# A change to a kernel

A Trainium2 kernel in raw Bass. Each change is traced through the code before it is run; then its result is given, and at the end why.

## The inputs

From the reference program:

~~~python
kernel_name = 'mk_decoder_postln_d1_seqx_r8_873c4c'
~~~

The reference program's inputs, by name, type and shape:

~~~text
x: float32 [16, 64, 256]
ctx_2048: float32 [16, 64, 256]
L0_attn_w_qc: float32 [256, 128]
L0_attn_w_qup: float32 [128, 2048]
L0_attn_w_kv_b: float32 [256, 128]
L0_attn_w_z_b: float32 [256, 128]
L0_attn_bias_b: float32 [32, 128]
L0_attn_w_k: float32 [256, 128]
L0_attn_w_v: float32 [256, 128]
L0_attn_wi_kv: float32 [256, 64]
L0_attn_wi_z: float32 [256, 64]
L0_attn_bias_i: float32 [32, 64]
L0_attn_w_dq: float32 [256, 64]
L0_attn_w_iuq: float32 [64, 256]
L0_attn_w_w: float32 [256, 4]
L0_attn_q_norm_w: float32 [128]
L0_attn_k_norm_w: float32 [128]
L0_attn_sink_logit: float32 [16]
L0_attn_group_w: float32 [4, 512, 64]
L0_attn_final_w: float32 [256, 256]
L0_xattn_decay: float32 [1, 16, 1]
L0_ffn_gate_w: float32 [8, 256]
L0_ffn_w1: float32 [8, 352, 256]
L0_ffn_w2: float32 [8, 256, 176]
L0_ffn_shared_gate_up_w: float32 [1408, 256]
L0_ffn_shared_down_w: float32 [256, 704]
L0_ffn_shared_gate_w: float32 [1, 256]
~~~

## The kernel

This version passes the check below. Parts that the changes do not touch are left out, as marked.

~~~python
from contextlib import ExitStack
import concourse.bass as bass
from concourse import mybir
F32 = mybir.dt.float32
F32R = mybir.dt.float32r
BF16 = mybir.dt.bfloat16
U32 = mybir.dt.uint32
ALU = mybir.AluOpType
ACT = mybir.ActivationFunctionType
AX_X = mybir.AxisListType.X
P = 128
BATCH, SEQ, HID = 16, 64, 256
TOK = BATCH * SEQ
TILES = TOK // P
KH = HID // P
HEADS, D, ROT = 16, 128, 64
HALF = HEADS // 2
UNITS = 2 * TILES
GROUPS, GDIM = 4, 64
BLK = 32
EXPERTS, I_MOE, I_SH = 8, 176, 704
MOE_ROWS = EXPERTS * I_MOE
FT = -(-(MOE_ROWS + I_SH) // P)
GATES = EXPERTS + 1
CHUNK = 512
TPC = CHUNK // P
LAG = 2
WB = 4
# ... lines 29 to 31 left out
def build(nc, x, xT, ctxT, w_qc, w_qup, w_kv, w_z, biasT, w_k, w_v, knw, qnw, sink, gw, fw, decay,
          gates, wffn, cosT, sinT, mask, ident, late, sel, iota, out):
    with ExitStack() as ctx:
# ... lines 35 to 38 left out
        def sem(name):
            return ctx.enter_context(nc.semaphore(name))
        ps_q = psum("ps_q", [P, 1024])
        ps_t = psum("ps_t", [P, 1024])
        ps_s = psum("ps_s", [P, 1024])
        ps_p = psum("ps_p", [P, 512])
        ps_o = psum("ps_o", [P, 512])
# ... lines 46 to 67 left out
        id_sb = sb("id_sb", [P, P])
# ... lines 69 to 71 left out
        sel_sb = sb("sel_sb", [3 * GATES, FT * P], BF16)
# ... lines 73 to 103 left out
        sg_sb = sb("sg_sb", [BATCH, HID])
        sgT = sb("sgT", [P, KH, BATCH])
        sgf = sb("sgf", [BATCH, HID])
# ... lines 107 to 109 left out
        r1 = sb("r1", [P, TILES, HID])
# ... lines 111 to 121 left out
        x1p = sb("x1p", [P, 2, HID])
        x1 = sb("x1", [P, 2, HID])
        x2p = sb("x2p", [P, 2, HID])
        x2 = sb("x2", [P, 2, HID])
# ... lines 126 to 131 left out
        x2T = ctx_sb
        x2T_hi = sb("x2T_hi", [P, KH, TOK], F32R)
        x2T_lo = sb("x2T_lo", [P, KH, TOK], F32R)
        lgT = sb("lgT", [GATES, CHUNK])
        lg = sb("lg", [P, TPC, GATES])
        lmax = sb("lmax", [P, TPC])
        ex = sb("ex", [P, TPC, GATES])
        top = sb("top", [P, TPC, 8])
        topi = sb("topi", [P, TPC, 8], U32)
        topf = sb("topf", [P, TPC, 2])
        pick = sb("pick", [P, 2, TPC, EXPERTS])
        den = sb("den", [P, TPC])
        cw = sb("cw", [P, TPC, GATES])
        cres = sb("cres", [P, 2, TPC, GATES])
        cparts = sb("cparts", [P, TPC, 3, GATES], BF16)
        cT = z_sb[0:3 * GATES].rearrange("p b m -> p (b m)").bitcast(BF16).rearrange("p (c n) -> p c n", c=2)
        w_raw = w_raws[:].rearrange("p (b n) -> p b n", b=WB)
        w_hi = whi_buf[:].rearrange("p (b n) -> p b n", b=WB)
        w_lo = wlo_buf[:].rearrange("p (b n) -> p b n", b=WB)
        act_g = q_a[:].rearrange("p u h d -> p u (h d)")
        act_c = q_b[:].rearrange("p u h d -> p u (h d)")
        h_sb = s_sb[:].rearrange("p u h j -> p u (h j)")
# ... lines 154 to 160 stand in the diff
        y_out = qs[:].rearrange("p u h d -> p (u h d)").rearrange("p (t n) -> p t n", n=HID)
        ld = {n: sem("ld_" + n) for n in ("wqc", "wk", "wv", "wc", "gw", "fw", "x", "norm", "rope",
                                           "mask", "id", "ctx", "decay", "late", "gates", "route", "bias")}
        ld_xT = [sem("ld_xT0"), sem("ld_xT1")]
        ld_wqup = [sem("ld_wqup0"), sem("ld_wqup1")]
        ld_w = [sem(f"ld_w{i}") for i in range(WB)]
        s_const, s_table = sem("s_const"), sem("s_table")
        s_qc_mm, s_v_mm, s_k_mm, s_c_mm = sem("s_qc_mm"), sem("s_v_mm"), sem("s_k_mm"), sem("s_c_mm")
        s_qc_hi, s_qc_lo, s_v_hi, s_v_lo = sem("s_qc_hi"), sem("s_qc_lo"), sem("s_v_hi"), sem("s_v_lo")
        s_wqup_hi, s_gw_hi, s_gw_lo = sem("s_wqup_hi"), sem("s_gw_hi"), sem("s_gw_lo")
        s_k_sq, s_k_ss, s_k_r, s_k_dve, s_k_t, s_kT = (sem("s_k_sq"), sem("s_k_ss"), sem("s_k_r"), sem("s_k_dve"),
                                                      sem("s_k_t"), sem("s_kT"))
        s_z, s_z_exp, s_c_act, s_skv_r, s_skv_mm = (sem("s_z"), sem("s_z_exp"), sem("s_c_act"),
                                                   sem("s_skv_r"), sem("s_skv_mm"))
        s_skv = sem("s_skv")
        s_kvx, s_scan, s_r_t, s_r1 = sem("s_kvx"), sem("s_scan"), sem("s_r_t"), sem("s_r1")
        s_q_mm, s_qs, s_q_sq, s_rope, s_q_ss, s_q_r = (sem("s_q_mm"), sem("s_qs"), sem("s_q_sq"), sem("s_rope"),
                                                      sem("s_q_ss"), sem("s_q_r"))
        s_rot, s_qT_t, s_qT, s_s_mm, s_s1, s_mask, s_max, s_sub = (sem("s_rot"), sem("s_qT_t"), sem("s_qT"),
                                                                  sem("s_s_mm"), sem("s_s1"), sem("s_mask"),
                                                                  sem("s_max"), sem("s_sub"))
        s_exp, s_l, s_norm, s_pT_t, s_pT, s_pv = (sem("s_exp"), sem("s_l"), sem("s_norm"), sem("s_pT_t"),
                                                 sem("s_pT"), sem("s_pv"))
        s_vg_mm, s_vg_tok = sem("s_vg_mm"), sem("s_vg_tok")
        s_vg = [sem("s_vg0"), sem("s_vg1")]
        s_oT, s_fin = sem("s_oT"), sem("s_fin")
        s_x1p, s_ln1, s_rs1, s_ln2, s_rs2, s_x2, s_x2_t, s_x2T, s_x2hi, s_x2lo = (
            sem("s_x1p"), sem("s_ln1"), sem("s_rs1"), sem("s_ln2"), sem("s_rs2"), sem("s_x2"), sem("s_x2_t"),
            sem("s_x2T"), sem("s_x2hi"), sem("s_x2lo"))
        s_lnc = sem("s_lnc")
        s_wqup_lo0, s_wqup_lo1 = sem("s_wqup_lo0"), sem("s_wqup_lo1")
        s_first, s_idb = sem("s_first"), sem("s_idb")
        s_pool, s_scan_in, s_skv_ss, s_mx, s_l0 = (sem("s_pool"), sem("s_scan_in"), sem("s_skv_ss"), sem("s_mx"),
                                                  sem("s_l0"))
        s_lg_mm, s_lgT, s_lg_t, s_lg, s_lsub, s_lexp, s_rt, s_cw, s_c_t, s_cT = (
            sem("s_lg_mm"), sem("s_lgT"), sem("s_lg_t"), sem("s_lg"), sem("s_lsub"), sem("s_lexp"), sem("s_rt"),
            sem("s_cw"), sem("s_c_t"), sem("s_cT"))
        s_whi, s_wlo, s_g_mm, s_u_mm, s_cb, s_silu, s_gc, s_h, s_hhi, s_hlo, s_dn = (
# ... lines 199 to 212 stand in the diff
            def load(dst, src, s):
                sp.dma_start(dst, src).then_inc(s, 16)
            def store(t):
                sp.wait_ge(s_yo, t + 1)
                sp.dma_start(out[tok(t)], y_out[:, t]).then_inc(s_st, 16)
            load(wqc_sb[:], w_qc.rearrange("(k p) n -> p k n", p=P), ld["wqc"])
            for c in range(2):
                cols = slice(c * 512, (c + 1) * 512)
                load(xT_sb[:, :, cols], xT[:, cols].rearrange("(k p) n -> p k n", p=P), ld_xT[c])
            load(wk_sb[:], w_k.rearrange("(k p) n -> p k n", p=P), ld["wk"])
            for i in range(2):
                load(wqup_sb[:, i * 1024:(i + 1) * 1024], w_qup[:, i * 1024:(i + 1) * 1024], ld_wqup[i])
            load(wv_sb[:], w_v.rearrange("(k p) n -> p k n", p=P), ld["wv"])
            load(wkv_sb[:], w_kv.rearrange("(k p) n -> p k n", p=P), ld["wc"])
            load(wz_sb[:], w_z.rearrange("(k p) n -> p k n", p=P), ld["wc"])
            load(ctx_sb[:], ctxT.rearrange("(k p) n -> p k n", p=P), ld["ctx"])
            load(gw_sb[:], gw.rearrange("p (a h o) -> p a h o", a=2, h=HALF), ld["gw"])
            load(fw_sb[:], fw.rearrange("(k p) n -> p k n", p=P), ld["fw"])
            load(x_sb[:], x.rearrange("(t p) n -> p t n", p=P), ld["x"])
            load(late_sb[:], late, ld["late"])
# ... lines 233 to 238 stand in the diff
                    sp.wait_ge(s_pv, 2 * (t - 1))
                for b in range(2):
# ... lines 241 to 254 stand in the diff
                store(t)
            sp.wait_ge(s_st, 16 * TILES)
        @block.scalar
        def _(act):
            def load(dst, src, s):
                act.dma_start(dst, src).then_inc(s, 16)
            load(decay_sb[:], decay, ld["decay"])
            load(id_sb[:], ident, ld["id"])
            load(cos_sb[:], cosT, ld["rope"])
            load(sin_sb[:], sinT, ld["rope"])
            load(knw_sb[:], knw, ld["norm"])
            load(qnw_sb[:], qnw, ld["norm"])
            load(mask_sb[:], mask, ld["mask"])
            load(sink_sb[:], sink, ld["mask"])
            load(bias_sb[:], biasT, ld["bias"])
            def wqup_half(i):
                cols = slice(i * 1024, (i + 1) * 1024)
                act.wait_ge(ld_wqup[i], 16)
                nc.scalar.copy(wqup_hi[:, cols], wqup_sb[:, cols]).then_inc(s_wqup_hi, 1)
# ... lines 274 to 277 left out
            nc.scalar.copy(qc_hi[:], ps_q[:]).then_inc(s_qc_hi, 1)
            wqup_half(1)
            act.wait_ge(ld["id"], 16)
            nc.scalar.copy(idb_sb[:], id_sb[:]).then_inc(s_idb, 1)
            act.wait_ge(s_k_mm, 1)
            act.wait_ge(s_table, 1)
            for t in range(TILES):
                if t >= 2:
                    act.wait_ge(s_k_ss, t - 1)
                nc.scalar.activation(junk[:, t % 2], ps_s[:, t * D:(t + 1) * D], ACT.Square,
                                     accum_out=k_ss[:, t:t + 1]).then_inc(s_k_ss, 1)
            def evac_q(u):
# ... lines 290 to 292 left out
                nc.scalar.copy(qs[:, u % 2], ps_q[:].rearrange("p (h d) -> p h d", d=D)).then_inc(s_qs, 1)
            def square_q(u):
                if u >= 2:
                    act.wait_ge(s_q_r, u - 1)
                for h in range(HALF):
                    c = TILES + HALF * u + h
                    act.wait_ge(s_k_ss if c < TILES + 2 else s_q_ss, c - 1 if c < TILES + 2 else c - 1 - TILES)
                    nc.scalar.activation(junk[:, c % 2], ps_q[:, h * D:(h + 1) * D], ACT.Square,
                                         accum_out=q_ss[:, u % 2, h:h + 1]).then_inc(s_q_ss, 1)
            def evac_qT(u):
# ... lines 303 to 305 left out
                nc.scalar.copy(qT[:, u % 2], ps_t[:]).then_inc(s_qT, 1)
            def evac_r(i):
                k, half = i // 2, i % 2
                act.wait_ge(s_r_t, i + 1)
                nc.scalar.activation(r1[:, half * 4:half * 4 + 4, k * P:(k + 1) * P],
                                     ps_p[:].rearrange("p (t d) -> p t d", d=P), ACT.Identity,
# ... lines 312 to 316 left out
            def evac_pT(u):
# ... lines 318 to 320 left out
                nc.scalar.copy(pT[:, u % 2], ps_p[:]).then_inc(s_pT, 1)
            def evac_vg(t):
# ... lines 323 to 325 left out
                nc.scalar.copy(vg_tok[:, t % 2], ps_t[:].rearrange("p (a h o) -> p a h o", a=2, o=GDIM)) \
                    .then_inc(s_vg_tok, 1)
            def evac_x2(t, ps):
                act.wait_ge(s_x2_t, t + 1)
                src = ps[:, 0:HID].rearrange("p (k n) -> p k n", k=KH)
                nc.scalar.copy(x2T[:, :, tok(t)], src).then_inc(s_x2T, 1)
                nc.scalar.copy(x2T_hi[:, :, tok(t)], src).then_inc(s_x2hi, 1)
            def route_copy(c, ps):
                act.wait_ge(s_lg_mm, c + 1)
                if c:
                    act.wait_ge(s_lg_t, c)
                nc.scalar.copy(lgT[:], ps[0:GATES, :]).then_inc(s_lgT, 1)
            def route_exp(c):
                act.wait_ge(s_lsub, c + 1)
                nc.scalar.activation(ex[:], lg[:], ACT.Exp).then_inc(s_lexp, 1)
# ... lines 341 to 346 stand in the diff
            nc.scalar.copy(v_hi[:], ps_t[:]).then_inc(s_v_hi, 1)
            act.wait_ge(ld["gw"], 16)
            nc.scalar.copy(gw_hi[:], gw_sb[:]).then_inc(s_gw_hi, 1)
            evac_qT(0)
            act.wait_ge(s_k_t, 1)
            nc.scalar.copy(kT[:], ps_s[:]).then_inc(s_kT, 1)
# ... lines 353 to 356 left out
            for n in range(UNITS):
                if 0 < n < UNITS - 1:
                    evac_q(n + 1)
                if n >= LAG:
                    evac_pT(n - LAG)
                if n:
                    evac_qT(n)
                if n == 13:
                    route_copy(0, ps_p)
# ... lines 366 to 368 left out
                    route_exp(0)
                if n >= 6 and n % 2 == 0:
                    evac_x2((n - 6) // 2, ps_p)
                if n == 0:
                    evac_q(1)
                if n + 1 < UNITS:
# ... lines 375 to 391 stand in the diff
                if j >= 2:
                    act.wait_ge(s_gc, j - 1)
                if j == 1:
                    evac_pT(UNITS - 1)
# ... lines 396 to 407 stand in the diff
                    route_copy(1, ps_o)
                if j == 11:
                    route_exp(1)
                if j == 15:
                    route_cT(1, ps_o)
        @block.tensor
        def _(pe):
            mm = nc.tensor.matmul
            def three(dst, w, a, first_, last_):
                (wh, wl), (ah, al) = w, a
                mm(dst, wh, ah, start=first_, stop=False)
                mm(dst, wl, ah, start=False, stop=False)
                return mm(dst, wh, al, start=False, stop=last_)
            pe.wait_ge(s_first, 1)
            for i in range(2):
                mm(ps_o[:], first_sb[:, 0:P], first_sb[:, 0:512], start=True, stop=True)
            pe.wait_ge(ld["wqc"], 16)
            for c in range(2):
                pe.wait_ge(ld_xT[c], 16)
                for k in range(KH):
                    i = mm(ps_q[:, c * 512:(c + 1) * 512], wqc_sb[:, k], xT_sb[:, k, c * 512:(c + 1) * 512],
# ... lines 429 to 431 left out
            for t in range(TILES):
                for k in range(KH):
                    i = mm(ps_s[:, tok(t)], xT_sb[:, k, tok(t)], wk_sb[:, k], start=k == 0, stop=k == KH - 1)
            i.then_inc(s_k_mm, 1)
            def values():
                pe.wait_ge(ld["wv"], 16)
                for c in range(2):
                    for k in range(KH):
                        i = mm(ps_t[:, c * 512:(c + 1) * 512], wv_sb[:, k], xT_sb[:, k, c * 512:(c + 1) * 512],
                               start=k == 0, stop=k == KH - 1)
                i.then_inc(s_v_mm, 1)
            def compress():
                pe.wait_ge(ld["wc"], 32)
                for w, ps in ((wz_sb, ps_o), (wkv_sb, ps_p)):
                    for k in range(KH):
                        blk = xT_sb[:, k].rearrange("p (b s) -> p b s", s=SEQ)[:, :, 0:BLK]
                        i = mm(ps[:], w[:, k], blk, start=k == 0, stop=k == KH - 1)
                    i.then_inc(s_c_mm, 1)
            def keys_turn():
                pe.wait_ge(ld["id"], 16)
                pe.wait_ge(s_k_dve, 7)
                for t in range(TILES):
                    i = nc.tensor.transpose(ps_s[:, tok(t)], k_n[:, t], id_sb[:])
                i.then_inc(s_k_t, 1)
            def scan_turn(i):
# ... lines 457 to 462 left out
                for t in range(4):
                    j = nc.tensor.transpose(ps_p[:, tok(t)], rT[:, k, tok(half * 4 + t)], id_sb[:])
# ... lines 465 to 485 left out
            def q_mm(u):
                t, hf = u // 2, u % 2
                pe.wait_ge(s_wqup_hi, hf + 1)
                pe.wait_ge((s_wqup_lo0, s_wqup_lo1)[hf], 1)
# ... lines 490 to 495 left out
                for c in range(2):
                    cols = slice(hf * 1024 + c * 512, hf * 1024 + (c + 1) * 512)
# ... lines 498 to 500 left out
            def q_turn(u):
# ... lines 502 to 504 left out
                if u >= 1:
                    pe.wait_ge(s_qT, u)
# ... lines 507 to 512 left out
            def scores(u):
                pe.wait_ge(s_qT, u + 1)
# ... lines 515 to 527 left out
            def p_turn(u):
                if u == 0:
                    pe.wait_ge(s_r1, 4)
                pe.wait_ge(s_norm, u + 1)
                for p in range(4):
                    i = nc.tensor.transpose(ps_p[:, p * P:(p + 1) * P],
                                            s_sb[:, u % 2, 2 * p:2 * p + 2].rearrange("p a j -> p (a j)"), id_sb[:])
                i.then_inc(s_pT_t, 1)
            def pv(u):
                t, hf = u // 2, u % 2
                pe.wait_ge(s_pT, u + 1)
                if u == 0:
                    pe.wait_ge(s_r1, 4)
                    pe.wait_ge(s_const, 1)
                if hf == 0:
                    pe.wait_ge(s_vg[t % 2], 64 * (t // 2 + 1))
                    if t:
                        pe.wait_ge(s_x1p, t)
                for g in range(2):
                    for p in range(2):
                        i = mm(ps_o[:, (2 * hf + g) * P:(2 * hf + g + 1) * P], vg[:, t % 2, 4 * hf + 2 * g + p].rearrange("p b o -> p (b o)"),
                               pT[:, u % 2, (2 * g + p) * P:(2 * g + p + 1) * P], start=p == 0, stop=p == 1)
                i.then_inc(s_pv, 1)
            def vg_mm(t):
                pe.wait_ge(s_qT, 2 * t + 1)
# ... lines 553 to 555 left out
                for a in range(2):
                    cols = (gw_hi[:, a], gw_lo[:, a])
                    i = three(ps_t[:, a * 512:(a + 1) * 512], (v_hi[:, tok(t)], v_lo[:, tok(t)]), cols, True, True)
                i.then_inc(s_vg_mm, 1)
            def final(t):
                pe.wait_ge(s_oT, 4 * (t + 1))
                for k in range(KH):
                    mm(ps_o[:, 0:HID], oT[:, t % 2, k], fw_sb[:, k], start=k == 0, stop=False)
                if t == 0:
                    pe.wait_ge(ld["late"], 16)
                mm(ps_o[:, 0:HID], late_sb[:, tok(t)], sgf[:], start=False, stop=True).then_inc(s_fin, 1)
            def x2_turn(t, ps):
                pe.wait_ge(s_x2, t + 1)
                for k in range(KH):
                    i = nc.tensor.transpose(ps[:, k * P:(k + 1) * P], x2[:, t % 2, k * P:(k + 1) * P], id_sb[:])
                i.then_inc(s_x2_t, 1)
            def logits(c, ps):
                pe.wait_ge(s_x2T, TPC * (c + 1))
                for k in range(KH):
                    i = mm(ps[0:GATES, :], gates_sb[:, k], x2T[:, k, c * CHUNK:(c + 1) * CHUNK],
                           start=k == 0, stop=k == KH - 1)
                i.then_inc(s_lg_mm, 1)
            def logits_turn(c, ps):
                pe.wait_ge(s_lgT, c + 1)
                for t in range(TPC):
                    i = nc.tensor.transpose(ps[:, t * GATES:(t + 1) * GATES], lgT[:, tok(t)],
                                            id_sb[0:GATES, 0:GATES])
                i.then_inc(s_lg_t, 1)
            def weights_turn(c, ps):
                pe.wait_ge(s_cw, c + 1)
                for t in range(TPC):
                    i = nc.tensor.transpose(ps[:].bitcast(BF16)[0:3 * GATES, tok(t)],
                                            cparts[:, t].rearrange("p a g -> p (a g)"), idb_sb[:])
                i.then_inc(s_c_t, 1)
# ... lines 590 to 595 left out
            for n in range(UNITS):
                if 0 < n < UNITS - 1:
                    q_mm(n + 1)
                if n >= 4 and n % 2 == 0:
                    final((n - 4) // 2)
                if n == 2:
                    block_step(4)
                if n >= LAG:
# ... lines 604 to 607 left out
                    p_turn(n - LAG)
                if n:
                    q_turn(n)
                if n == 13:
                    pe.wait_ge(s_pT, n - 1)
                    pe.wait_ge(ld["gates"], 16)
                    logits(0, ps_p)
                if n >= LAG:
                    pv(n - LAG)
                if n >= 6 and n % 2 == 0:
                    x2_turn((n - 6) // 2, ps_p)
                if n % 2 == 0:
                    vg_mm(n // 2)
                scores(n)
                if n == 13:
                    logits_turn(0, ps_p)
                if n < 2:
                    scan_turn(2 * n)
# ... lines 626 to 641 stand in the diff
                    pe.wait_ge(s_x2lo, TPC)
                if j == FT:
                    pe.wait_ge(s_x2lo, TILES)
# ... lines 645 to 666 stand in the diff
                pe.wait_ge(s_hlo, j + 1)
# ... lines 668 to 699 stand in the diff
                if j in X2_LATE:
                    pe.wait_ge(s_x1p, TILES)
                    pe.wait_ge(s_x2hi, X2_LATE[j])
                    x2_turn(X2_LATE[j], ps_o)
                if j == 8:
                    pe.wait_ge(s_x2hi, 8)
                    logits(1, ps_o)
                if j == 9:
                    logits_turn(1, ps_o)
                if j == 15:
# ... lines 710 to 716 stand in the diff
        def _(pool):
            cnt = [0]
            def link(i):
                cnt[0] += 1
                i.then_inc(s_pool, 1)
                pool.wait_ge(s_pool, cnt[0])
            def power(dst, src, scale, eps, rows=P):
                link(nc.gpsimd.tensor_scalar(dst, src, scale, eps, ALU.mult, ALU.add))
                return nc.gpsimd.tensor_tensor(dst, dst, nhalf[0:rows, 0:dst.shape[-1]], ALU.pow)
# ... lines 726 to 733 left out
            pool.wait_ge(s_wqup_hi, 2)
            nc.gpsimd.tensor_tensor(wqup_lo[:, 1024:2048], wqup_sb[:, 1024:2048],
                                    wqup_hi[:, 1024:2048].bitcast(F32), ALU.subtract).then_inc(s_wqup_lo1, 1)
            pool.wait_ge(s_k_ss, TILES)
# ... lines 738 to 743 left out
            def rot(u):
                pool.wait_ge(s_rope, u + 1)
                nc.gpsimd.tensor_tensor(qs[:, u % 2, :, 0:ROT], q_a[:, u % 2], q_b[:, u % 2], ALU.add) \
                    .then_inc(s_rot, 1)
            def sub_max(u):
                hs = slice((u % 2) * HALF, (u % 2 + 1) * HALF)
# ... lines 750 to 759 left out
                    .then_inc(s_norm, 1)
            def ln_power(rs, mv, t, wait, done):
                pool.wait_ge(wait, t + 1)
                link(nc.gpsimd.tensor_scalar(rs[:, t % 2:t % 2 + 1], mv[:, t % 2, 1:2], 1.0, LN_EPS,
                                             ALU.mult, ALU.add))
                nc.gpsimd.tensor_tensor(rs[:, t % 2:t % 2 + 1], rs[:, t % 2:t % 2 + 1], nhalf[:, 0:1], ALU.pow) \
# ... lines 766 to 772 stand in the diff
            nc.gpsimd.tensor_tensor(gw_lo[:], gw_sb[:], gw_hi[:].bitcast(F32), ALU.subtract).then_inc(s_gw_lo, 1)
            for n in range(UNITS):
                r_q(n)
                if n >= 1:
                    sub_max(n - 1)
                if n >= 5 and n % 2 == 1:
                    ln_power(rs2, mv2, (n - 5) // 2, s_ln2, s_rs2)
                if n >= 4 and n % 2 == 0:
                    ln_power(rs1, mv1, (n - 4) // 2, s_ln1, s_rs1)
                if n + 1 < UNITS:
# ... lines 783 to 794 stand in the diff
                if j >= 1 and j + WB - 2 < NIT:
                    low_w(j + WB - 2)
                for k, power_, rs, mv, a, b in ((0, 6, rs1, mv1, s_ln1, s_rs1), (1, 6, rs2, mv2, s_ln2, s_rs2),
                                                (3, 7, rs1, mv1, s_ln1, s_rs1), (4, 7, rs2, mv2, s_ln2, s_rs2)):
                    if j == k:
                        ln_power(rs, mv, power_, a, b)
                if FT + 2 <= j < FT + 2 + TPC:
                    ln_power(rs3, mv3, j - FT - 2, s_ln3, s_rs3)
            for t in range(TPC):
                ln_power(rs3, mv3, TPC + t, s_ln3, s_rs3)
        @block.vector
        def _(dve):
            tt = nc.vector.tensor_tensor
            dve.wait_ge(s_wqup_hi, 1)
            tt(wqup_lo[:, 0:1024], wqup_sb[:, 0:1024], wqup_hi[:, 0:1024].bitcast(F32), ALU.subtract) \
                .then_inc(s_wqup_lo0, 1)
            dve.wait_ge(s_qc_hi, 1)
            tt(qc_lo[:], ps_q[:], qc_hi[:].bitcast(F32), ALU.subtract).then_inc(s_qc_lo, 1)
            def scan(k):
# ... lines 814 to 816 left out
                nc.vector.tensor_tensor_scan(rT[:, k], dk[:, k], kvx[:, k], 0.0, ALU.mult, ALU.add) \
                    .then_inc(s_scan, 1)
            def block_norm():
                dve.wait_ge(s_skv_mm, 1)
                nc.vector.tensor_copy(skv_t[:], ps_o[0:BATCH, 0:P]).then_inc(s_z, 1)
                dve.wait_ge(s_z, 8)
                tt(skv_sq[:], skv_t[:], skv_t[:], ALU.mult).then_inc(s_z, 1)
                dve.wait_ge(s_z, 9)
                nc.vector.tensor_reduce(skv_ss[:], skv_sq[:], AX_X, ALU.add).then_inc(s_skv_ss, 1)
# ... lines 826 to 828 left out
            def block_copy(i, dst, src, done):
                dve.wait_ge(s_skv_mm, i)
                nc.vector.tensor_copy(dst, src).then_inc(done, 1)
            h = ROT // 2
            def rope(u):
# ... lines 834 to 837 left out
                tt(q_a[:, u % 2], q[:, :, 0:ROT], bc(cos_sb[:].unsqueeze(1), [P, HALF, ROT]), ALU.mult)
                tt(q_b[:, u % 2, :, 0:h], q[:, :, h:ROT], bc(sin_sb[:, 0:h].unsqueeze(1), [P, HALF, h]), ALU.mult)
                tt(q_b[:, u % 2, :, h:ROT], q[:, :, 0:h], bc(sin_sb[:, h:ROT].unsqueeze(1), [P, HALF, h]),
                   ALU.mult).then_inc(s_rope, 1)
            def scale(u):
# ... lines 843 to 846 left out
                sp_ = ps_s[:].rearrange("p (h b j) -> p h b j", b=2, j=SEQ)
                for b in range(2):
                    rows = slice(b * 64, b * 64 + 64)
                    tt(s_sb[rows, u % 2], sp_[rows, :, b], bc(q_r[rows, u % 2].unsqueeze(2), [64, HALF, SEQ]),
# ... lines 851 to 858 left out
            def sums(u):
# ... lines 860 to 862 left out
                nc.vector.tensor_reduce(l_sb[:, u % 2], s_sb[:, u % 2], AX_X, ALU.add).then_inc(s_l0, 1)
                dve.wait_ge(s_l0, 2 * u + 1)
                tt(l_sb[:, u % 2], l_sb[:, u % 2], sk_sb[:, u % 2], ALU.add).then_inc(s_l0, 1)
# ... lines 866 to 876 left out
            def ln_a(t):
                p = t % 2
                dve.wait_ge(s_fin, t + 1)
                tt(x1p[:, p], ps_o[:, 0:HID], x_sb[:, t], ALU.add).then_inc(s_x1p, 1)
                dve.wait_ge(s_x1p, t + 1)
                nc.vector.bn_stats(st1[:, p], x1p[:, p]).then_inc(s_lnc, 1)
                dve.wait_ge(s_lnc, 4 * t + 1)
                nc.vector.bn_aggr(mv1[:, p], st1[:, p]).then_inc(s_ln1, 1)
            def ln_b(t):
# ... lines 886 to 888 left out
                nc.vector.tensor_scalar(x1[:, p], x1p[:, p], mv1[:, p, 0:1], rs1[:, p:p + 1],
                                        ALU.subtract, ALU.mult).then_inc(s_lnc, 1)
                dve.wait_ge(s_lnc, 4 * t + 2)
                tt(x2p[:, p], x1[:, p], r1[:, t], ALU.mult).then_inc(s_lnc, 1)
                dve.wait_ge(s_lnc, 4 * t + 3)
                nc.vector.bn_stats(st2[:, p], x2p[:, p]).then_inc(s_lnc, 1)
# ... lines 895 to 904 left out
            def x2_lo(t):
                dve.wait_ge(s_x2hi, t + 1)
                dve.wait_ge(s_x2T, t + 1)
                tt(x2T_lo[:, :, tok(t)], x2T[:, :, tok(t)], x2T_hi[:, :, tok(t)].bitcast(F32), ALU.subtract) \
# ... lines 909 to 914 left out
            def route_a(c, ps):
                dve.wait_ge(s_lg_t, c + 1)
                nc.vector.tensor_copy(lg[:], ps[:, 0:TPC * GATES].rearrange("p (t g) -> p t g", g=GATES)) \
                    .then_inc(s_lg, 1)
                dve.wait_ge(s_lg, c + 1)
                link(nc.vector.tensor_reduce(lmax[:], lg[:, :, 0:EXPERTS], AX_X, ALU.max))
                tt(lg[:, :, 0:EXPERTS], lg[:, :, 0:EXPERTS], bc(lmax[:].unsqueeze(2), [P, TPC, EXPERTS]),
                   ALU.subtract)
                nc.vector.tensor_scalar(lg[:, :, EXPERTS:], lg[:, :, EXPERTS:], -1.0, None, ALU.mult) \
                    .then_inc(s_lsub, 1)
            def route_b(c):
                dve.wait_ge(s_lexp, c + 1)
                for t in range(TPC):
                    i = nc.vector.max(top[:, t], ex[:, t, 0:EXPERTS])
                link(i)
                for t in range(TPC):
                    i = nc.vector.max_index(topi[:, t], top[:, t], ex[:, t, 0:EXPERTS])
                link(i)
                link(nc.vector.tensor_copy(topf[:], topi[:, :, 0:2]))
                for r in range(2):
# ... lines 935 to 940 stand in the diff
                link(nc.vector.reciprocal(den[:], den[:]))
            def route_c(c):
                tt(cw[:, :, 0:EXPERTS], pick[:, 0], bc(den[:].unsqueeze(2), [P, TPC, EXPERTS]), ALU.mult)
                link(nc.vector.tensor_scalar(ex[:, :, EXPERTS:], ex[:, :, EXPERTS:], 1.0, None, ALU.add))
                link(nc.vector.reciprocal(cw[:, :, EXPERTS:], ex[:, :, EXPERTS:]))
                if c:
                    dve.wait_ge(s_c_t, c)
                link(nc.vector.tensor_copy(cparts[:, :, 0], cw[:]))
                link(tt(cres[:, 0], cw[:], cparts[:, :, 0], ALU.subtract))
                link(nc.vector.tensor_copy(cparts[:, :, 1], cres[:, 0]))
                link(tt(cres[:, 1], cres[:, 0], cparts[:, :, 1], ALU.subtract))
                nc.vector.tensor_copy(cparts[:, :, 2], cres[:, 1]).then_inc(s_cw, 1)
# ... lines 953 to 957 left out
            for t in range(TILES):
                i = nc.vector.scalar_tensor_tensor(k_n[:, t], ps_s[:, tok(t)], k_r[:, t:t + 1], knw_sb[:],
# ... lines 960 to 962 left out
            tt(k_a[:], k_n[:, :, 0:ROT], bc(cos_sb[:].unsqueeze(1), [P, TILES, ROT]), ALU.mult).then_inc(s_k_dve, 1)
            tt(k_b[:, :, 0:h], k_n[:, :, h:ROT], bc(sin_sb[:, 0:h].unsqueeze(1), [P, TILES, h]), ALU.mult) \
                .then_inc(s_k_dve, 1)
            tt(k_b[:, :, h:ROT], k_n[:, :, 0:h], bc(sin_sb[:, h:ROT].unsqueeze(1), [P, TILES, h]), ALU.mult) \
                .then_inc(s_k_dve, 1)
            dve.wait_ge(s_k_dve, 5)
            tt(k_n[:, :, 0:ROT], k_a[:], k_b[:], ALU.add).then_inc(s_k_dve, 1)
            dve.wait_ge(s_k_dve, 6)
            tt(k_n[:], k_n[:], bc(qnw_sb[:].unsqueeze(1), [P, TILES, D]), ALU.mult).then_inc(s_k_dve, 1)
            dve.wait_ge(s_v_hi, 1)
            tt(v_lo[:], ps_t[:], v_hi[:].bitcast(F32), ALU.subtract).then_inc(s_v_lo, 1)
            dve.wait_ge(s_c_mm, 2)
            dve.wait_ge(ld["bias"], 16)
            zp = ps_o[:].rearrange("p (b m) -> p b m", m=BLK)
            cp = ps_p[:].rearrange("p (b m) -> p b m", m=BLK)
            tt(z_sb[:], zp, bc(bias_sb[:].unsqueeze(1), [P, BATCH, BLK]), ALU.add).then_inc(s_z, 1)
# ... lines 979 to 981 left out
            tt(z_sb[:], z_sb[:], bc(z_max[:].unsqueeze(2), [P, BATCH, BLK]), ALU.subtract).then_inc(s_z, 1)
            dve.wait_ge(s_z_exp, 1)
            nc.vector.tensor_reduce(z_sum[:], z_sb[:], AX_X, ALU.add).then_inc(s_z, 1)
            dve.wait_ge(s_z, 4)
            tt(z_sb[:], z_sb[:], cp, ALU.mult).then_inc(s_z, 1)
            nc.vector.reciprocal(z_sum[:], z_sum[:]).then_inc(s_z, 1)
            dve.wait_ge(s_z, 6)
            nc.vector.tensor_reduce(c_num[:], z_sb[:], AX_X, ALU.add).then_inc(s_z, 1)
            dve.wait_ge(s_z, 7)
            tt(c_sb[:], c_num[:], z_sum[:], ALU.mult).then_inc(s_skv, 1)
            dve.wait_ge(ld["mask"], 32)
            for n in range(UNITS):
                if n < 2:
                    scan(n)
                if n == 2:
# ... lines 997 to 1004 stand in the diff
                    turn_o((n - 3) // 2)
                if n >= 5 and n % 2 == 1:
                    ln_c((n - 5) // 2)
                if n >= 7 and n % 2 == 1:
                    x2_lo((n - 7) // 2)
                if n == 14:
# ... lines 1011 to 1020 stand in the diff
                if n == 1:
                    block_copy(3, sg_sb[:], ps_o[0:BATCH, 0:HID], s_skv)
                    block_copy(4, sgT[:], ps_o[:, 0:KH * BATCH].rearrange("p (k b) -> p k b", k=KH), s_skv)
                if n >= 3 and n % 2 == 1:
                    if n == 3:
# ... lines 1026 to 1054 stand in the diff
                dve.wait_ge(s_cb, j + 1)
                tt(act_c[:, j % 2], act_g[:, j % 2], ps_p[:], ALU.mult).then_inc(s_gc, 1)
                dve.wait_ge(s_gc, j + 1)
                dve.wait_ge(s_u_mm, j + 1)
                if j >= 2:
                    dve.wait_ge(s_hhi, j - 1)
                else:
                    dve.wait_ge(s_pT_t, UNITS - LAG + j + 1)
                tt(h_sb[:, j % 2], act_c[:, j % 2], ps_t[:, (j % 2) * CHUNK:(j % 2 + 1) * CHUNK], ALU.mult) \
                    .then_inc(s_h, 1)
                dve.wait_ge(s_hhi, j + 1)
                if j >= 2:
                    dve.wait_ge(s_dn, j - 1)
                tt(h_lo[:, j % 2], h_sb[:, j % 2], h_hi[:, j % 2].bitcast(F32), ALU.subtract).then_inc(s_hlo, 1)
# ... lines 1069 to 1076 left out
                    ln_b(7)
                if j == 4:
                    ln_c(7)
                if j - 1 in X2_LATE:
                    x2_lo(X2_LATE[j - 1])
                if j == 9:
                    route_a(1, ps_o)
# ... lines 1084 to 1089 stand in the diff
                if FT + 2 <= j < FT + 2 + TPC:
                    ln_y_a(j - FT - 2)
                if FT + 3 <= j < FT + 3 + TPC:
                    ln_y_b(j - FT - 3)
            y_evac(1)
            for t in range(TPC):
                ln_y_a(TPC + t)
                if t:
                    ln_y_b(TPC + t - 1)
            ln_y_b(TILES - 1)
def _constants(np):
    f = np.float32
    inv = (f(1.0) / f(10000.0) ** (np.arange(0, ROT, 2, dtype=f) / f(ROT))).astype(f)
# ... lines 1103 to 1105 left out
    rows = np.arange(FT * P)
# ... lines 1107 to 1118 left out
def kernel(**inputs):
# ... lines 1120 to 1123 left out
    x = a["x"].reshape(TOK, HID)
# ... lines 1125 to 1128 left out
    fill = np.zeros((FT * P - MOE_ROWS - I_SH, HID), np.float32)
    w1, gu = a["ffn_w1"], a["ffn_shared_gate_up_w"]
    wg = np.concatenate([w1[:, :I_MOE].reshape(MOE_ROWS, HID), gu[:I_SH], fill])
    wu = np.concatenate([w1[:, I_MOE:].reshape(MOE_ROWS, HID), gu[I_SH:], fill])
    wd = np.concatenate([a["ffn_w2"].transpose(0, 2, 1).reshape(MOE_ROWS, HID), a["ffn_shared_down_w"].T, fill])
    up = np.stack([w.reshape(FT, P, KH, P).transpose(0, 3, 2, 1) for w in (wg, wu)], 3)
    wffn = np.concatenate([up.reshape(FT, P, KH * 2 * P), wd.reshape(FT, P, HID)], 2)
    data = {
        "x": x, "xT": x.T, "ctxT": a["ctx_2048"].reshape(TOK, HID).T,
# ... lines 1138 to 1140 left out
        "gw": gw, "fw": a["attn_final_w"], "decay": np.repeat(a["xattn_decay"].reshape(-1), HID // HEADS).reshape(KH, P).T,
        "gates": np.concatenate([a["ffn_gate_w"], a["ffn_shared_gate_w"]]).T, "wffn": wffn,
# ... lines 1143 to 1150 left out
    out = nc.dram_tensor("out_dram", (TOK, HID), F32, kind="ExternalOutput").ap()
    build(nc, out=out, **args)
    r = _run(nc, [arrays], core_ids=[0])
    return r.results[0]["out_dram"].reshape(BATCH, SEQ, HID)
~~~

## The check

Each version is built for the chip and then run in the instruction-level simulator with its race detector on. The run must end, and the outputs must be finite and agree with the reference within bounds. A version can fail by a data race, a semaphore race, a deadlock, NaN or inf, wrong values, a read of memory that it has not written, or a refusal by the build. The simulator fills memory that was never written with NaN and refuses most reads of bytes that still belong to an earlier tile.

## Change 1, to the kernel above

~~~diff
--- before.py
+++ after.py
@@ -154,7 +154,6 @@
         h_hi = qc_hi[:].rearrange("p (u n) -> p u n", u=2)
         h_lo = qc_lo[:].rearrange("p (u n) -> p u n", u=2)
         yT = xT_sb[:, :, 0:CHUNK]
-        y_sb = x1p
         st3 = sb("st3", [P, 2, 6])
         mv3 = sb("mv3", [P, 2, 2])
         rs3 = sb("rs3", [P, 2])
@@ -199,14 +198,19 @@
             sem("s_whi"), sem("s_wlo"), sem("s_g_mm"), sem("s_u_mm"), sem("s_cb"), sem("s_silu"), sem("s_gc"),
             sem("s_h"), sem("s_hhi"), sem("s_hlo"), sem("s_dn"))
         s_y3 = sem("s_y3")
-        s_yT, s_y_t, s_y, s_ln3, s_rs3, s_yo, s_st = (sem("s_yT"), sem("s_y_t"), sem("s_y"), sem("s_ln3"),
+        s_yT, s_y_t, s_ln3, s_rs3, s_yo, s_st = (sem("s_yT"), sem("s_y_t"), sem("s_ln3"),
                                                      sem("s_rs3"), sem("s_yo"), sem("s_st"))
         NIT = 2 * FT
-        X2_LATE = {2: 5, 3: 6, 6: 7}
+        W_EARLY = {12: 0, 14: 1, 15: 2}
+        X2_LATE = {3: 5, 4: 6, 7: 7}
         def bc(ap, shape):
             return ap.to_broadcast(shape)
         def tok(t):
             return slice(t * P, (t + 1) * P)
+        def y_ps(n):
+            if n < TPC:
+                return ps_o[:, 0:HID]
+            return (ps_q, ps_t)[(n - TPC) // 2][:, (n % 2) * CHUNK:(n % 2) * CHUNK + HID]
         block = ctx.enter_context(nc.Block())
         @block.sync
         def _(sp):
@@ -233,6 +237,11 @@
             load(gates_sb[:], gates.rearrange("(k p) n -> p k n", p=P), ld["gates"])
             load(sel_sb[:], sel, ld["route"])
             load(iota_sb[:], iota, ld["route"])
+            sp.wait_ge(s_wqup_hi, 2)
+            sp.wait_ge(s_wqup_lo0, 1)
+            sp.wait_ge(s_wqup_lo1, 1)
+            for j in range(WB):
+                load(w_raw[:, (j - 1) % WB], wffn[j], ld_w[j % WB])
             for t in range(TILES):
                 sp.wait_ge(s_vg_tok, t + 1)
                 if t >= 2:
@@ -241,14 +250,10 @@
                     for par in range(2):
                         sp.dma_start(vg[par * 64:par * 64 + 64, t % 2, :, b], vg_tok[b * 64:b * 64 + 64, t % 2, par]) \
                           .then_inc(s_vg[t % 2], 16)
-            sp.wait_ge(s_wqup_hi, 2)
-            sp.wait_ge(s_wqup_lo0, 1)
-            sp.wait_ge(s_wqup_lo1, 1)
-            for j in range(NIT):
-                if j >= WB:
-                    sp.wait_ge(s_whi, j - WB + 1)
-                    sp.wait_ge(s_wlo, j - WB + 1)
-                load(w_raw[:, j % WB], wffn[j % FT], ld_w[j % WB])
+            for j in range(WB, NIT):
+                sp.wait_ge(s_whi, j - WB + 1)
+                sp.wait_ge(s_wlo, j - WB + 1)
+                load(w_raw[:, (j - 1) % WB], wffn[j % FT], ld_w[j % WB])
                 if FT + 10 <= j < FT + 10 + TPC:
                     store(j - FT - 10)
             for t in range(TPC, TILES):
@@ -341,6 +346,11 @@
             def route_cT(c, ps):
                 act.wait_ge(s_c_t, c + 1)
                 nc.scalar.copy(cT[:, c], ps[:].bitcast(BF16)[0:3 * GATES, 0:CHUNK]).then_inc(s_cT, 1)
+            def split_w(j):
+                act.wait_ge(ld_w[j % WB], 16 * (j // WB + 1))
+                if j >= WB:
+                    act.wait_ge(s_dn, j - WB + 1)
+                nc.scalar.copy(w_hi[:, (j - 1) % WB], w_raw[:, (j - 1) % WB]).then_inc(s_whi, 1)
             evac_q(0)
             square_q(0)
             act.wait_ge(s_v_mm, 1)
@@ -375,17 +385,11 @@
                     square_q(n + 1)
                 if n % 2 == 0:
                     evac_vg(n // 2)
+                if n in W_EARLY:
+                    split_w(W_EARLY[n])
                 if n < 2:
                     evac_r(2 * n)
                     evac_r(2 * n + 1)
-            def split_w(j):
-                act.wait_ge(ld_w[j % WB], 16 * (j // WB + 1))
-                if j >= WB:
-                    act.wait_ge(s_dn, j - WB + 1)
-                nc.scalar.copy(w_hi[:, j % WB], w_raw[:, j % WB]).then_inc(s_whi, 1)
-            for j in range(WB - 1):
-                split_w(j)
-            route_cT(0, ps_q)
             evac_pT(UNITS - 2)
             exp(UNITS - 1)
             for j in range(NIT):
@@ -396,12 +400,16 @@
                 act.wait_ge(s_g_mm, j + 1)
                 nc.scalar.activation(act_g[:, j % 2], ps_q[:, (j % 2) * CHUNK:(j % 2 + 1) * CHUNK], ACT.Silu) \
                     .then_inc(s_silu, 1)
-                if j >= 1 and j + WB - 2 < NIT:
+                if j == 0:
+                    route_cT(0, ps_p)
+                if j >= 1 and j + WB - 2 < NIT and j != 12:
                     split_w(j + WB - 2)
                 act.wait_ge(s_h, j + 1)
                 if j >= 2:
                     act.wait_ge(s_dn, j - 1)
                 nc.scalar.copy(h_hi[:, j % 2], h_sb[:, j % 2]).then_inc(s_hhi, 1)
+                if j == 12:
+                    split_w(j + WB - 2)
                 if j in X2_LATE:
                     evac_x2(X2_LATE[j], ps_o)
                 if j == 8:
@@ -626,16 +634,22 @@
                     block_step(2 * n)
                     scan_turn(2 * n + 1)
                     block_step(2 * n + 1)
-            final(TILES - 2)
+            p_turn(UNITS - 2)
             pe.wait_ge(s_qs, UNITS)
             pe.wait_ge(s_q_ss, UNITS * HALF)
-            weights_turn(0, ps_q)
-            p_turn(UNITS - 2)
+            def spread(j):
+                c, f = j // FT, j % FT
+                pe.wait_ge(s_cT, c + 1)
+                if j >= 1:
+                    pe.wait_ge(s_gc, j)
+                if j < LAG:
+                    pe.wait_ge(s_pT, UNITS - LAG + j + 1)
+                mm(ps_p[:], sel_sb[:, tok(f)], cT[:, c], start=True, stop=True).then_inc(s_cb, 1)
             def up(j):
                 c, f = j // FT, j % FT
                 toks = slice(c * CHUNK, (c + 1) * CHUNK)
                 if j == 0:
-                    pe.wait_ge(s_cT, 1)
+                    pe.wait_ge(s_qT, UNITS)
                 pe.wait_ge(s_whi, j + 1)
                 pe.wait_ge(s_wlo, j + 1)
                 if j == 0:
@@ -645,22 +659,16 @@
                 if j >= 2:
                     pe.wait_ge(s_silu, j - 1)
                 for s, ps, done in ((0, ps_q, s_g_mm), (1, ps_t, s_u_mm)):
+                    if s and j >= 2:
+                        spread(j)
                     dst = ps[:, (j % 2) * CHUNK:(j % 2 + 1) * CHUNK]
                     if s and j >= 2:
                         pe.wait_ge(s_h, j - 1)
                     for k in range(KH):
                         cols = slice(k * HID + s * P, k * HID + (s + 1) * P)
-                        i = three(dst, (w_hi[:, j % WB, cols], w_lo[:, j % WB, cols]),
+                        i = three(dst, (w_hi[:, (j - 1) % WB, cols], w_lo[:, (j - 1) % WB, cols]),
                                   (x2T_hi[:, k, toks], x2T_lo[:, k, toks]), k == 0, k == KH - 1)
                     i.then_inc(done, 1)
-            def spread(j):
-                c, f = j // FT, j % FT
-                pe.wait_ge(s_cT, c + 1)
-                if j >= 1:
-                    pe.wait_ge(s_gc, j)
-                if j < LAG:
-                    pe.wait_ge(s_pT, UNITS - LAG + j + 1)
-                mm(ps_p[:], sel_sb[:, tok(f)], cT[:, c], start=True, stop=True).then_inc(s_cb, 1)
             def down(j):
                 c, f = j // FT, j % FT
                 pe.wait_ge(s_hhi, j + 1)
@@ -668,32 +676,37 @@
                 if j == 0:
                     pe.wait_ge(s_s1, 2 * UNITS)
                 if j == FT:
-                    pe.wait_ge(s_yT, KH)
+                    pe.wait_ge(s_yT, 2)
                 for k in range(KH):
                     cols = slice(2 * HID + k * P, 2 * HID + (k + 1) * P)
-                    i = three(ps_s[:, k * CHUNK:(k + 1) * CHUNK], (w_hi[:, j % WB, cols], w_lo[:, j % WB, cols]),
+                    i = three(ps_s[:, k * CHUNK:(k + 1) * CHUNK], (w_hi[:, (j - 1) % WB, cols], w_lo[:, (j - 1) % WB, cols]),
                               (h_hi[:, j % 2], h_lo[:, j % 2]), f == 0, f == FT - 1)
                 i.then_inc(s_dn, 1)
             def y_turn(c, t):
                 n = c * TPC + t
-                pe.wait_ge(s_yT, KH * (c + 1))
-                if n >= 1:
-                    pe.wait_ge(s_y, n)
+                pe.wait_ge(s_yT, 2 * c + t // 2 + 1)
+                if c == 0 and t >= 1:
+                    pe.wait_ge(s_yo, n)
                 for k in range(KH):
-                    i = nc.tensor.transpose(ps_o[:, k * P:(k + 1) * P], yT[:, k, tok(t)], id_sb[:])
+                    i = nc.tensor.transpose(y_ps(n)[:, k * P:(k + 1) * P], yT[:, k, tok(t)], id_sb[:])
                 i.then_inc(s_y_t, 1)
             pe.wait_ge(ld["route"], 32)
             for j in range(NIT):
                 up(j)
                 if j == 0:
-                    pv(UNITS - 2)
+                    final(TILES - 2)
+                    pe.wait_ge(s_pT, UNITS - 1)
+                    weights_turn(0, ps_p)
                 if j == 1:
                     pe.wait_ge(s_gc, 1)
                     p_turn(UNITS - 1)
                     down(0)
                     pv(UNITS - 1)
-                spread(j)
-                if j >= 2:
+                if j < 2:
+                    spread(j)
+                    if j == 0:
+                        pv(UNITS - 2)
+                elif j < NIT - 2:
                     down(j - 1)
                 if j == 2:
                     final(TILES - 1)
@@ -710,7 +723,8 @@
                     weights_turn(1, ps_o)
                 if FT + 2 <= j < FT + 2 + TPC:
                     y_turn(0, j - FT - 2)
-            down(NIT - 1)
+            for j in range(NIT - 3, NIT):
+                down(j)
             for t in range(TPC):
                 y_turn(1, t)
         @block.gpsimd
@@ -766,7 +780,7 @@
                     .then_inc(done, 1)
             def low_w(j):
                 pool.wait_ge(s_whi, j + 1)
-                nc.gpsimd.tensor_tensor(w_lo[:, j % WB], w_raw[:, j % WB], w_hi[:, j % WB].bitcast(F32),
+                nc.gpsimd.tensor_tensor(w_lo[:, (j - 1) % WB], w_raw[:, (j - 1) % WB], w_hi[:, (j - 1) % WB].bitcast(F32),
                                         ALU.subtract).then_inc(s_wlo, 1)
             rot(0)
             pool.wait_ge(s_gw_hi, 1)
@@ -783,12 +797,14 @@
                     rot(n + 1)
                 if n >= 1:
                     norm(n - 1)
+                if n == 13:
+                    low_w(0)
+                if n == 15:
+                    low_w(1)
                 if n == 0:
                     pool.wait_ge(s_skv_ss, 1)
                     power(skv_r[:], skv_ss[:], 1.0 / D, RMS_EPS, BATCH).then_inc(s_skv_r, 1)
-            low_w(0)
             sub_max(UNITS - 1)
-            low_w(1)
             norm(UNITS - 1)
             low_w(2)
             for j in range(NIT):
@@ -935,6 +951,7 @@
                     i = tt(pick[:, r], bc(iota_sb[:].unsqueeze(1), [P, TPC, EXPERTS]),
                            bc(topf[:, :, r:r + 1], [P, TPC, EXPERTS]), ALU.is_equal)
                 link(i)
+            def route_weights(c):
                 link(tt(pick[:, 0], pick[:, 0], pick[:, 1], ALU.add))
                 link(tt(pick[:, 0], pick[:, 0], ex[:, :, 0:EXPERTS], ALU.mult))
                 link(nc.vector.tensor_reduce(den[:], pick[:, 0], AX_X, ALU.add))
@@ -997,8 +1014,6 @@
                     block_copy(5, sgf[:], ps_o[0:BATCH, 0:HID], s_const)
                 if n + 1 < UNITS:
                     rope(n + 1)
-                if n == 13:
-                    route_a(0, ps_p)
                 if n >= 1:
                     sums(n - 1)
                 if n >= 3 and n % 2 == 1:
@@ -1011,10 +1026,12 @@
                     dve.wait_ge(ld["route"], 32)
                     route_b(0)
                 if n == 15:
-                    route_c(0)
+                    route_weights(0)
                 if n >= 4 and n % 2 == 0:
                     ln_b((n - 4) // 2)
                 scale(n)
+                if n == 13:
+                    route_a(0, ps_p)
                 if n == 0:
                     block_norm()
                     block_copy(2, skvT[:], ps_o[:, 0:BATCH], s_skv)
@@ -1026,29 +1043,30 @@
                         dve.wait_ge(ld["x"], 16)
                         dve.wait_ge(s_r1, 4)
                     ln_a((n - 3) // 2)
+            route_c(0)
             sums(UNITS - 1)
             def y_evac(c):
                 dve.wait_ge(s_dn, FT * (c + 1))
                 if c:
                     dve.wait_ge(s_y_t, TPC)
-                for k in range(KH):
-                    tt(yT[:, k], ps_s[:, k * CHUNK:(k + 1) * CHUNK], x2T[:, k, c * CHUNK:(c + 1) * CHUNK],
-                       ALU.add).then_inc(s_yT, 1)
+                for i in range(2):
+                    toks = slice(i * 2 * P, (i + 1) * 2 * P)
+                    ally = slice(c * CHUNK + i * 2 * P, c * CHUNK + (i + 1) * 2 * P)
+                    tt(yT[:, :, toks], ps_s[:].rearrange("p (k n) -> p k n", k=KH)[:, :, toks],
+                       x2T[:, :, ally], ALU.add).then_inc(s_yT, 1)
             def ln_y_a(n):
                 p = n % 2
                 dve.wait_ge(s_y_t, n + 1)
                 if n >= 2:
                     dve.wait_ge(s_yo, n - 1)
-                nc.vector.tensor_copy(y_sb[:, p], ps_o[:, 0:HID]).then_inc(s_y, 1)
-                dve.wait_ge(s_y, n + 1)
-                nc.vector.bn_stats(st3[:, p], y_sb[:, p]).then_inc(s_y3, 1)
+                nc.vector.bn_stats(st3[:, p], y_ps(n)).then_inc(s_y3, 1)
                 dve.wait_ge(s_y3, n + 1)
                 nc.vector.bn_aggr(mv3[:, p], st3[:, p]).then_inc(s_ln3, 1)
             def ln_y_b(n):
                 p = n % 2
                 dve.wait_ge(s_rs3, n + 1)
                 dve.wait_ge(s_ln3, n + 1)
-                nc.vector.tensor_scalar(y_out[:, n], y_sb[:, p], mv3[:, p, 0:1], rs3[:, p:p + 1],
+                nc.vector.tensor_scalar(y_out[:, n], y_ps(n), mv3[:, p, 0:1], rs3[:, p:p + 1],
                                         ALU.subtract, ALU.mult).then_inc(s_yo, 1)
             for j in range(NIT):
                 dve.wait_ge(s_silu, j + 1)
@@ -1084,6 +1102,8 @@
                 if j == 12:
                     route_b(1)
                 if j == 13:
+                    route_weights(1)
+                if j == 14:
                     route_c(1)
                 if j == FT:
                     y_evac(0)
~~~

### Trace

1. The diff, hunk by hunk.
 - `y_sb` is dropped. `s_y` is dropped. `W_EARLY` is added, `X2_LATE` keys move to 3, 4, 7, and `y_ps(n)` is added (ps_o for n<4, halves of ps_q and ps_t for n=4..7).
 - SP: loads 0..3 move ahead of the vg DMAs, and the slot becomes `(j - 1) % WB`.
 - ACT: `split_w` runs at n=12, 14, 15. `route_cT(0, ps_p)` moves to j=0, and the split at j=12 moves after h_hi.
 - PE: `final(6)` and `weights_turn(0, ps_p)` follow `up(0)`. `spread` sits inside `up` for j>=2, the last three `down` calls trail, and `y_turn` waits on `s_yT` and `s_yo`.
 - Pool: `low_w(0)` and `low_w(1)` move to n=13 and n=15.
 - DVE: `route_weights` is split off, `route_a(0)` and `route_c(0)` are moved, `y_evac` goes by token halves, and `ln_y_a`/`ln_y_b` read PSUM directly.

2. Weight slots. One tile is 512+256 = 768 columns, so load 0 takes slot 3 (columns 2304..3071), and loads 1, 2, 3 take slots 0, 1, 2. Load 4 waits `s_whi` >= 1 and `s_wlo` >= 1 and reuses slot 3, which split 0 and low 0 have read. Semaphore `ld_w[j % WB]` still pairs load and split. The declarations of `w_raws`, `whi_buf` and `wlo_buf` are left out. `wqup_sb` has 2048 columns; if it lies at the front, slot 3 is clear of it, and the three waits on `s_wqup_hi`, `s_wqup_lo0`, `s_wqup_lo1` cover the raw reads.

3. Does an early split overwrite `wqup_hi` while `q_mm` still reads it? Split 1 runs at ACT n=14, after `evac_q(15)` in the same trip. That copy takes the result of `q_mm(15)`, the last one, though its wait line is left out. Split 2 at n=15 is later still. `low_w(1)` waits `s_whi` >= 2, so it follows too. No conflict is shown.

4. Does `up(0)` overwrite live PSUM? PE waits `s_qs` >= 16 and `s_q_ss` >= 128 for ps_q. The new `pe.wait_ge(s_qT, UNITS)` covers ps_t, and `evac_vg(7)` precedes `evac_qT(15)` on ACT. Both banks are released.

5. Does the new use of ps_p close? `p_turn(14)` follows `pv(13)`, which waited `s_pT` >= 14. `weights_turn(0, ps_p)` waits `s_pT` >= 15. `spread(0)` waits `s_cT` >= 1, raised by `route_cT(0, ps_p)` after silu(0). `p_turn(15)` waits `s_gc` >= 1. `spread(1)` waits `s_pT` >= 16. Each reader ends before the next writer.

6. Does moving `final(6)` behind `up(0)` lock? DVE at n=15 stands in `ln_a(6)` on `s_fin` >= 7. `up(0)` needs `s_wlo` >= 1 (Pool n=13), `s_x2lo` >= 4 (DVE n=13) and `s_qT` >= 16, none of which follows `ln_a(6)`. `s_cw` comes from `route_c(0)` just after it, and `weights_turn(0)` comes after `final(6)`. The order is consistent.

7. Spread inside up. At j=2, PE issues the gate matmuls, then `spread(2)` waits `s_gc` >= 2, from DVE j=1, which needs `s_silu` >= 2 and `s_cb` >= 2, both supplied by trip 1. The up half then waits `s_h` >= 1. A middle trip, j=17: gate, `s_gc` >= 17, `s_h` >= 16, then `down(16)`. No cycle forms.

8. The trailing downs. FT = ceil(2112/128) = 17, so NIT = 34. In-loop downs are 0..30, with 31, 32, 33 after. ACT h_hi(32) waits `s_dn` >= 31, met by `down(30)` at PE j=31. h_hi(33) waits `s_dn` >= 32, met by the trailing `down(31)`. `up(33)` needs `s_h` >= 32 and `s_gc` >= 33, both reachable with `s_dn` at 31. The last split, 33, runs at ACT j=31 and needs `s_dn` >= 30. This tail closes.

9. `y_evac(0)` at DVE j=17 waits `s_dn` >= 17, met by `down(16)` at PE j=17. It raises `s_yT` twice, and `down(17)` at PE j=18 waits for 2. The shapes are [P, 2, 256] on all three operands. This count agrees.

10. First-half y turns. PE at j=19 runs `y_turn(0, 0)`: `s_yT` >= 1, no wait on `s_yo`, and `s_y_t` becomes 1. DVE at j=19 runs `ln_y_a(0)`, which waits `s_y_t` >= 1 and passes. `ln_y_b` is not called, since its range starts at `FT + 3` = 20.

11. Trip j=20. Question: who raises `s_yo` for the second transpose? PE calls `y_turn(0, 1)`, n=1, where the new lines say `if c == 0 and t >= 1:` and `pe.wait_ge(s_yo, n)`, so PE needs `s_yo` >= 1. The only increment is in `ln_y_b`, `.then_inc(s_yo, 1)`, and the first is `ln_y_b(0)`. DVE at j=20 has, in this order, `if FT + 2 <= j < FT + 2 + TPC:` / `ln_y_a(j - FT - 2)` and then `if FT + 3 <= j < FT + 3 + TPC:` / `ln_y_b(j - FT - 3)`. So `ln_y_a(1)` comes first, and begins with `dve.wait_ge(s_y_t, n + 1)`, that is `s_y_t` >= 2. The second increment of `s_y_t` is at the end of `y_turn(0, 1)`, behind the wait on `s_yo`.

12. Is there an escape? Before the change PE waited `s_y` >= 1, raised by the copy in `ln_y_a(0)` at DVE j=19, so PE could go on. That copy and its semaphore are gone. No hunk reorders the two DVE calls; the last DVE hunk ends at `y_evac(0)`, and those four lines stand unchanged. Vector and Tensor each process their waits in program order; the Trainium skill states that ACT and DVE queues are strict FIFO, and that on TensorE only weight loads are pulled ahead. PE therefore holds at `s_yo` = 0 and DVE at `s_y_t` = 1. ACT and Pool raise neither semaphore. The cycle is met on every schedule.

13. Remaining places. `y_turn(1, t)` carries no `s_yo` wait and goes to four separate bank positions. Its ps_q and ps_t banks were last read by steps before `down(33)`. `bn_stats` and `tensor_scalar` each take one PSUM tensor, which is legal for Vector. `X2_LATE` shifts by one on PE, ACT and DVE alike, with `ln_c(7)` at DVE j=4 ahead of the turn at j=7.

14. Weighing. Aliasing of the left-out buffers is only a possibility, while the j=20 cycle is certain: PE waits for `ln_y_b(0)`, which stands behind `ln_y_a(1)`, which waits for that same PE turn. The forecast is a hang there, after trips 0 to 19 run cleanly.

Verdict before the run: it deadlocks (chance of passing: 3 in 100).

### Result

The version deadlocked.

~~~text
DeadlockException: Deadlock detected!
simulate(): machine quiescent with 24 timeline(s) still parked — deadlock:
  core 0 I-192: parked on SemWait { wait: SyncWait { sync_type: semaphore, id: 210, ant_name: Some("s_whi"), wait_mode: sem_ge_imm, wait_value: Some(24), wait_reg: None }, receive_overhead_ns: 0 }
  core 0 I-2615: parked on SemWait { wait: SyncWait { sync_type: semaphore, id: 226, ant_name: Some("s_yo"), wait_mode: sem_ge_imm, wait_value: Some(1), wait_reg: None }, receive_overhead_ns: 29 }
  core 0 I-3324: parked on SemWait { wait: SyncWait { sync_type: semaphore, id: 224, ant_name: Some("s_ln3"), wait_mode: sem_ge_imm, wait_value: Some(2), wait_reg: None }, receive_overhead_ns: 35 }
[cut]
~~~

## Trying a fix

Step 11 found it: the parked wait `s_yo` >= 1 is `y_turn(0, 1)`, and `s_ln3` >= 2 is Pool's `ln_power` for tile 1, starved by `ln_y_a(1)`. The message is cut before Vector's wait. `ln_y_b(n - 1)` must precede `ln_y_a(n)` in the loop.

~~~diff
--- before.py
+++ after.py
@@ -1108,8 +1108,8 @@
                 if j == FT:
                     y_evac(0)
+                if FT + 3 <= j < FT + 3 + TPC:
+                    ln_y_b(j - FT - 3)
                 if FT + 2 <= j < FT + 2 + TPC:
                     ln_y_a(j - FT - 2)
-                if FT + 3 <= j < FT + 3 + TPC:
-                    ln_y_b(j - FT - 3)
             y_evac(1)
             for t in range(TPC):
~~~

At j=20, `ln_y_b(0)` needs only `s_rs3` >= 1, from Pool's trip 19, and `s_ln3` >= 1. It raises `s_yo`, so `y_turn(0, 1)` frees `ln_y_a(1)`; trips 21 to 23 repeat this. The tail needs no swap, because `y_turn(1, t)` does not wait on `s_yo`. Remaining risk is a fault after trip 20 that the hang hid, in the trailing downs or the second-half banks; the counts there agree. Chance of passing: 88 in 100.

The patched version passed the check.

The run confirms that the swap cures the hang, and trips 20 to 33 and the tail now finish; it was not run on a chip. It adds no wait and gives up nothing of the change. The release of `ln_y_a` repeats only at trips 21 and 22, not at 23: `ln_y_a(3)`, the last in the loop, is at j=22, and trip 23 has `ln_y_b(3)` alone.

## Why change 1 failed

Each wait stands in front of the increment that the other engine needs; this comes from the code. The Trainium skill's hang guide names unsatisfiable semaphore waits as a cause, so a chip would hang too (not run).

Before the change, `s_y` came from the copy inside `ln_y_a(0)` at j=19, so PE could transpose tile 1 without waiting for the normalisation of tile 0.

The trace in hindsight. The real cause was reached: steps 11 and 12 decide the case, and they hold. Recounted: FT = 17, NIT = 34, first turn at j=19, in-loop downs 0 to 30, final split 33 at ACT j=31. Step 2 on the alias of `wqup_sb`, step 3 on the wait inside `evac_q`, and the aliasing doubt in step 14 rested on left-out lines. The failing run never reached the tail of steps 8 and 13. The patched version differs by the swap alone and passed, so the early splits, the slots, the trailing downs and `y_turn(1, t)` passed the check as the change wrote them.

To carry over. When a buffer copy is removed and its release wait moves to a later-stage semaphore, walk one trip of both engines in issue order: the consumer's final stage for the item whose buffer item n reuses (item n-1 where there is one buffer) must stand before its first wait for item n.
